# A change to a kernel

A Trainium2 kernel in Tile for eight cores. Each change is traced through the code before it is run; then its result is given, and at the end why.

## The inputs

From the reference program:

~~~python
kernel_name = 'mk_early_fusion_d1_tok_img1024_r4_20f143'
~~~

The reference program's inputs, by name, type and shape, before any split over the cores:

~~~text
x: bfloat16 [16, 256, 64, 2]
txt: bfloat16 [16, 128, 256]
L0_tok_log_dt: bfloat16 [256]
L0_tok_inv_A_real: bfloat16 [256, 64]
L0_tok_A_imag: bfloat16 [256, 64]
L0_tok_B_ri: bfloat16 [256, 64, 2]
L0_attn_rby: bfloat16 [3]
L0_attn_Wq: bfloat16 [256, 256]
L0_attn_bq: bfloat16 [256]
L0_attn_Wk: bfloat16 [256, 256]
L0_attn_bk: bfloat16 [256]
L0_attn_Wv: bfloat16 [256, 256]
L0_attn_bv: bfloat16 [256]
L0_attn_Wo: bfloat16 [256, 256]
L0_attn_bo: bfloat16 [256]
L0_attn_ln_gamma: bfloat16 [256]
L0_attn_ln_beta: bfloat16 [256]
L0_ffn_shared_up: bfloat16 [2, 128, 256]
L0_ffn_shared_down: bfloat16 [2, 256, 128]
L0_ffn_routed_up: bfloat16 [16, 128, 256]
L0_ffn_routed_down: bfloat16 [16, 256, 128]
L0_ffn_router_w: bfloat16 [16, 256]
~~~

## The kernel

This version passes the check below. Parts that the changes do not touch are left out, as marked.

~~~python
import math
import numpy as np
import concourse.bass as bass
import concourse.tile as tile
from concourse import mybir
from concourse.masks import make_identity
F32 = mybir.dt.float32
BF = mybir.dt.bfloat16
ACT = mybir.ActivationFunctionType
ALU = mybir.AluOpType
AX = mybir.AxisListType
ALL = ("core_a", "core_b", "hbm")
GROUPS = [list(range(8))]
S = 384
# ... lines 15 to 23 left out
def _pos_table():
# ... lines 25 to 31 left out
    t = pos[:, :, None] / den[None, None, :] / (2 * math.pi)
    return np.repeat(t, 2, axis=2).astype(np.float32)
MROW = np.zeros((128, 4), np.float32)
AMASK = np.where(np.arange(128) % 32 >= 16, 0x7FFF, 0xFFFF).astype(np.uint16).reshape(128, 1)
# ... lines 36 to 38 left out
def kernel(tc, ins, outs):
    nc = tc.nc
    out = outs[0]
    with (
        tc.sbuf_pool(name="const", bufs=1) as cp,
        tc.psum_pool(name="ps", bufs=2) as pp,
    ):
        with tc.sbuf_pool(name="early", bufs=1) as ep:
            st = _early(tc, nc, ins, cp, ep, pp)
        with tc.sbuf_pool(name="work", bufs=2, reuse_waits="tile") as wp:
            _late(tc, nc, out, cp, wp, pp, st)
def _early(tc, nc, ins, cp, ep, pp):
    V, A, G, T = nc.vector, nc.scalar, nc.gpsimd, nc.tensor
    def ps2(dtype=F32):
        if dtype == F32:
            return pp.tile([128, 2, 512], F32, tag="s", name="pss")
        return pp.tile([128, 2, 1024], BF, tag="s", name="psz")
    def psc():
        return pp.tile([128, 512], F32, tag="c", name="psc")
    def ps(dtype=F32):
        if dtype == F32:
            return pp.tile([128, 512], F32, tag="a", name="psa")
        return pp.tile([128, 1024], BF, tag="a", name="psb")
    idb = cp.tile([128, 128], BF, name="idb")
    make_identity(nc, idb[:])
    prm = ep.tile([16, 2, 128], BF, name="prm")
    nc.sync.dma_start(out=prm[:, 0, :], in_=ins["L0_tok_inv_A_real"][:, :].rearrange("(g h) n -> g (h n)", h=2))
    ldt = ep.tile([16, 2], BF, name="ldt")
    nc.sync.dma_start(out=ldt[:], in_=ins["L0_tok_log_dt"][:].rearrange("(g h) -> g h", h=2))
    nc.sync.dma_start(out=prm[:, 1, :], in_=ins["L0_tok_A_imag"][:, :].rearrange("(g h) n -> g (h n)", h=2))
    bri = ep.tile([16, 128, 2], BF, name="bri")
    nc.sync.dma_start(out=bri[:], in_=ins["L0_tok_B_ri"][:, :, :].rearrange("(g h) n r -> g (h n) r", h=2))
    ctn = ep.tile([128, 4, 128], BF, name="ctn")
    nc.sync.dma_start(out=ctn[:], in_=ins["x"][:, :, :, :].rearrange("c (m f) n r -> (c m) f (n r)", f=4))
    wrm = cp.tile([1, 2], F32, name="wrm")
    V.memset(wrm[:], 0.0)
    A.activation(wrm[:], wrm[:], ACT.Exp)
    wn = {}
    for nm in ("Wq", "Wk", "Wv", "Wo"):
        w = ep.tile([128, 2, 256], BF, name="n" + nm)
        nc.sync.dma_start(out=w[:], in_=ins["L0_attn_" + nm][:, :].rearrange("(o p) i -> p o i", p=128))
        wn[nm] = w
    bqn = ep.tile([8, 32], BF, name="bqn")
    nc.sync.dma_start(out=bqn[:], in_=ins["L0_attn_bq"][:].rearrange("(o d) -> o d", o=8))
    ams = cp.tile([128, 1], mybir.dt.uint16, name="ams")
    amsd = nc.inline_tensor(AMASK, name="amsd")
    nc.sync.dma_start(out=ams[:], in_=amsd[:, :])
    msk = cp.tile([128, 4], F32, name="msk")
    mskd = nc.inline_tensor(MROW, name="mskd")
    nc.sync.dma_start(out=msk[:], in_=mskd[:, :])
    rby = cp.tile([128, 3], BF, name="rby")
    nc.sync.dma_start(out=rby[:], in_=ins["L0_attn_rby"][:].partition_broadcast(128))
    t0 = ep.tile([128, 3, 256], F32, name="t0")
    post = nc.inline_tensor(_pos_table(), name="postab")
    nc.sync.dma_start(out=t0[:], in_=post[:, :, :])
    txt = cp.tile([128, 2, 256], BF, name="txt")
    nc.sync.dma_start(out=txt[:], in_=ins["txt"][:, :, :].rearrange("b p d -> p b d"))
    bc = {}
    for nm in ("bv", "bo", "ln_gamma", "ln_beta"):
        w = cp.tile([128, 256], BF, name="c" + nm)
        nc.sync.dma_start(out=w[:], in_=ins["L0_attn_" + nm][:].partition_broadcast(128))
        bc[nm] = w
    rwn = ep.tile([16, 256], BF, name="rwn")
    nc.sync.dma_start(out=rwn[:], in_=ins["L0_ffn_router_w"][:, :])
    upn = cp.tile([128, 18, 256], BF, name="upn")
    dnn = cp.tile([128, 18, 2, 128], BF, name="dnn")
    nc.sync.dma_start(out=upn[:, 0:2, :], in_=ins["L0_ffn_shared_up"][:, :, :].rearrange("r e h -> e r h"))
    nc.sync.dma_start(out=dnn[:, 0:2, :, :], in_=ins["L0_ffn_shared_down"][:, :, :].rearrange("r (u p) e -> p r u e", p=128))
    ruv = ins["L0_ffn_routed_up"][:, :, :].rearrange("r e h -> e r h")
    rdv = ins["L0_ffn_routed_down"][:, :, :].rearrange("r (u p) e -> p r u e", p=128)
    for q in range(4):
        nc.sync.dma_start(out=upn[:, 2 + 4 * q : 6 + 4 * q, :], in_=ruv[:, 4 * q : 4 * q + 4, :])
        nc.sync.dma_start(out=dnn[:, 2 + 4 * q : 6 + 4 * q, :, :], in_=rdv[:, 4 * q : 4 * q + 4, :, :])
    ldb = ep.tile([16, 2, 64], BF, name="ldb")
    G.tensor_copy(ldb[:], ldt[:].unsqueeze(2).to_broadcast([16, 2, 64]))
    pkp = ps2(BF)
    pin = [prm[:, 0, :], ldb[:].rearrange("g h n -> g (h n)"), prm[:, 1, :], bri[:, :, 0], bri[:, :, 1]]
    for i, ap in enumerate(pin):
        T.transpose(pkp[:, 0, 16 * i : 16 * i + 16], ap, idb[0:16, 0:16])
    pv = pkp[:, 0, 0:80].rearrange("p (a g) -> p a g", g=16)
    ex = ep.tile([128, 2, 16], F32, name="ex")
    A.activation(ex[:], pv[:, 0:2, :], ACT.Exp)
    B2 = ep.tile([128, 2, 16], F32, name="B2")
    A.mul(B2[:], pv[:, 3:5, :], 2.0)
    P = ep.tile([128, 2, 17, 16], F32, name="P")
    U = ep.tile([128, 2, 16], F32, name="U")
    sq = ep.tile([128, 2, 16], F32, name="sq")
    V.scalar_tensor_tensor(U[:, 0, :], ex[:, 0, :], -0.5, ex[:, 1, :], ALU.mult, ALU.mult)
    V.scalar_tensor_tensor(U[:, 1, :], pv[:, 2, :], 0.5, ex[:, 1, :], ALU.mult, ALU.mult)
    V.tensor_mul(sq[:], U[:], U[:])
    V.tensor_add(sq[:, 0, :], sq[:, 0, :], sq[:, 1, :])
    V.scalar_tensor_tensor(sq[:, 1, :], U[:, 0, :], -2.0, sq[:, 0, :], ALU.mult, ALU.add)
    V.tensor_scalar(sq[:, 1, :], sq[:, 1, :], 1.0, None, ALU.add)
    V.tensor_scalar(sq[:, 0, :], sq[:, 0, :], -1.0, 1.0, ALU.mult, ALU.add)
    V.reciprocal(sq[:, 1, :], sq[:, 1, :])
    V.tensor_mul(P[:, 0, 1, :], sq[:, 0, :], sq[:, 1, :])
    V.scalar_tensor_tensor(P[:, 1, 1, :], U[:, 1, :], 2.0, sq[:, 1, :], ALU.mult, ALU.mult)
    ctp = ps2(BF)
    cv = ctp[:].rearrange("p a f -> p (a f)")[:, 0:512].rearrange("p (r u f) -> p r u f", r=2, u=2)
    for r in range(2):
        for u in range(2):
            for h in range(2):
                T.transpose(cv[64 * h : 64 * h + 64, r, u, :], ctn[:, u * 2 + h, r::2], idb[:])
    ct = ep.tile([128, 16, 2, 16], BF, name="ct")
    for r in range(2):
        A.mul(
            ct[:, :, r, :].rearrange("p (m u) c -> p u m c", u=2),
            cv[:, r].rearrange("p u (c m) -> p u m c", c=16),
            1.0 - 2.0 * r,
        )
    Yb = ep.tile([128, 16, 2, 2, 4, 16], BF, name="Yb")
    G1 = ep.tile([128, 4, 16], F32, name="G1")
    G2 = ep.tile([128, 4, 2, 16], F32, name="G2")
    def products(eng, a, t):
        if t == 0:
            in1 = G1[:, a, :].unsqueeze(2).unsqueeze(3).to_broadcast([128, 16, 2, 16])
        else:
            in1 = G2[:, a].rearrange("p r g -> p g r").unsqueeze(3).to_broadcast([128, 16, 2, 16])
        return eng.tensor_mul(Yb[:, :, t, :, a, :], ct[:], in1)
    G.tensor_copy(G1[:, 0, :], B2[:, 0, :])
    G.tensor_copy(G2[:, 0, 1, :], B2[:, 1, :])
    G.tensor_scalar(G2[:, 0, 0, :], B2[:, 1, :], -1.0, None, ALU.mult)
    products(G, 0, 0)
    products(G, 0, 1)
    Pb = ep.tile([128, 2, 64, 16], BF, name="Pb")
    V.memset(Pb[:, 0, 0:1, :], 1.0)
# ... lines 165 to 171 stand in the diff
        zi = P[:, 1:2, n : n + 1, :].to_broadcast([128, 2, n, 16])
        V.tensor_mul(m1[:, :, 0:n, :], src, zr)
        V.tensor_mul(m2[:, :, 0:n, :], src, zi)
# ... lines 175 to 180 stand in the diff
    def zsq(o, z):
        q = zt[:, 0, 0]
        V.tensor_mul(q, z, z)
        V.scalar_tensor_tensor(o[:, 1, :], z[:, 0, :], 2.0, z[:, 1, :], ALU.mult, ALU.mult)
        V.tensor_sub(o[:, 0, :], q[:, 0, :], q[:, 1, :])
    def zmul(o, z, w, n):
        a, b_ = zt[:, 0, 0:n], zt[:, 1, 0:n]
        V.tensor_mul(a, z, w[:, 0:1, :].unsqueeze(1).to_broadcast([128, n, 2, 16]))
        V.tensor_mul(b_, z, w[:, 1:2, :].unsqueeze(1).to_broadcast([128, n, 2, 16]))
        V.tensor_sub(o[0], a[:, :, 0, :], b_[:, :, 1, :])
        V.tensor_add(o[1], a[:, :, 1, :], b_[:, :, 0, :])
    zsq(ZZ[:, 0], P[:, :, 16, :])
    zsq(ZZ[:, 1], ZZ[:, 0])
    zsq(ZZ[:, 2], ZZ[:, 1])
    zmul((ZZ[:, 3:4, 0, :], ZZ[:, 3:4, 1, :]), ZZ[:, 1:2], ZZ[:, 2], 1)
    zmul((G1[:, 1:4, :], G2[:, 1:4, 1, :]), ZZ[:, 1:4], B2[:], 3)
# ... lines 197 to 202 stand in the diff
    V.tensor_mul(b2[:], Pb[:, :, 1:32, :], z32[:, 1:2, :].unsqueeze(2).to_broadcast([128, 2, 31, 16]))
# ... lines 204 to 231 stand in the diff
        for c2 in range(2):
            for h in range(2):
                tot += cc.remote_dma_broadcast_einops(
                    hk[:, c2, h, :],
                    Ks[64 * h + c2 : 64 * h + 64 : 2].rearrange("p g b -> p (g b)"),
                    remote_sem=cc.sems[0],
                    rearrange="R (a S) (g b) -> S (R g) (a b)",
                    sizes={"a": 4, "g": 16, "b": 64},
# ... lines 240 to 263 stand in the diff
    gam = cp.tile([128, 256], F32, name="gam")
    G.tensor_scalar(gam[:], bc["ln_gamma"][:], scl[:, 3:4], None, ALU.mult)
    wT = {}
    for nm in ("Wk", "Wq"):
        w = cp.tile([128, 2, 16, 32], BF, name="t" + nm)
        if nm == "Wk":
            V.memset(w[:], 0.0)
        p = ps(BF)
        for o in range(2):
            for i in range(2):
                T.transpose(p[:, i * 256 + o * 128 : i * 256 + o * 128 + 128], wn[nm][:, o, i * 128 : i * 128 + 128], idb[:])
        for i in range(2):
            pv = p[:, i * 256 : i * 256 + 256].rearrange("p (h d) -> p h d", d=16)
            A.copy(w[:, i, :, 0:16], pv)
            if nm == "Wq":
                A.copy(w[:, i, :, 16:32], pv)
        wT[nm] = w
    for nm in ("Wv", "Wo"):
        w = cp.tile([128, 2, 256], BF, name="t" + nm)
        p = ps(BF)
        for o in range(2):
            for i in range(2):
                T.transpose(p[:, i * 256 + o * 128 : i * 256 + o * 128 + 128], wn[nm][:, o, i * 128 : i * 128 + 128], idb[:])
        A.copy(w[:].rearrange("p i o -> p (i o)"), p[:, 0:512])
        wT[nm] = w
    bq2 = ep.tile([8, 2, 2, 16], BF, name="bq2")
    G.tensor_copy(bq2[:], bqn[:].rearrange("o (h d) -> o h d", h=2).unsqueeze(2).to_broadcast([8, 2, 2, 16]))
    bcol = cp.tile([128, 4], F32, name="bcol")
    p = ps(BF)
    for u in range(2):
        T.transpose(p[64 * u : 64 * u + 64, 0:8], bq2[:].rearrange("o h r d -> o (h r d)"), idb[0:8, 0:8])
    for u in range(2):
        V.tensor_copy(bcol[64 * u : 64 * u + 64, :], p[64 * u : 64 * u + 64, u:8:2])
    onesb = cp.tile([128, 128], BF, name="onesb")
    V.memset(onesb[:], 1.0)
    hpw = cp.tile([128, 4], F32, name="hpw")
    G.memset(hpw[:, 0:3], -0.5)
    G.memset(hpw[:, 3:4], 0.5)
    wsq = ep.tile([128, 512], F32, name="wsq")
    wac = ep.tile([128, 1], F32, name="wac")
    wab = ep.tile([128, 1], BF, name="wab")
    cc1 = cp.tile([128, 1], F32, name="cc1")
    A.activation(wsq[:], wn["Wk"][:].rearrange("p o i -> p (o i)"), ACT.Square, accum_out=wac[:])
    V.tensor_scalar(wab[:], wac[:], 1.0 / 256.0, None, ALU.mult)
    p = ps()
    T.matmul(p[:, 0:1], lhsT=onesb[:], rhs=wab[:], start=True, stop=True)
    V.tensor_copy(cc1[:], p[:, 0:1])
    G.tensor_tensor(cc1[:], cc1[:], hpw[:, 3:4], ALU.pow)
    G.tensor_tensor(cc1[:], cc1[:], msk[:, 1:2], ALU.mult)
    rw = cp.tile([128, 2, 16], BF, name="rw")
    p = ps(BF)
    for i in range(2):
        T.transpose(p[:, 16 * i : 16 * i + 16], rwn[:, 128 * i : 128 * i + 128], idb[0:16, 0:16])
    V.tensor_copy(rw[:].rearrange("p i e -> p (i e)"), p[:, 0:32])
    sel = cp.tile([128, 16, 128], BF, name="sel")
    G.tensor_copy(sel[:], idb[:, 0:16].unsqueeze(2).to_broadcast([128, 16, 128]))
    return dict(
        txt=txt, hk=hk, pe=pe, pebo=pebo, bc=bc, scl=scl, gam=gam, wT=wT, bcol=bcol, cc1=cc1, rw=rw, upn=upn, dnn=dnn,
        idb=idb, onesb=onesb, hpw=hpw, msk=msk, ams=ams, sel=sel, ps=ps, ps2=ps2, psc=psc,
    )
def _late(tc, nc, out, cp, wp, pp, st_):
    V, A, G, T = nc.vector, nc.scalar, nc.gpsimd, nc.tensor
    txt, hk, pe, pebo, bc, scl, gam, wT, bcol, cc1, rw, upn, dnn, idb, onesb, hpw, msk, ams, sel, ps, ps2, psc = (
# ... lines 327 to 376 stand in the diff
                T.matmul(
                    kbp[:, g : g + 1],
                    lhsT=wT["Wk"][:, i, 4 * g : 4 * g + 4, :].rearrange("p h d -> p (h d)"),
                    rhs=xmb[:, i : i + 1],
                    start=(g == 0 and i == 0),
                    stop=(i == 1),
                    skip_group_check=True,
# ... lines 384 to 406 stand in the diff
                T.matmul(
# ... lines 408 to 414 stand in the diff
                ALU.mult,
# ... lines 416 to 423 stand in the diff
                sp = ps2()
                for d in range(2):
                    h = hp * 2 + d
# ... lines 427 to 434 stand in the diff
                V.reduce_max(mx[:, t, 2 * hp : 2 * hp + 2], sp[:, :, 0:S], axis=AX.X)
        ng = wp.tile([128, 3, 16], BF, name="ng", bufs=1)
        V.tensor_copy(ng[:], mx[:])
        np_ = ps(BF)
        for t in range(3):
            T.transpose(np_[0:16, t * 128 : t * 128 + 128], ng[:, t, :], idb[:])
# ... lines 441 to 650 stand in the diff
~~~

## The check

Each version is built for the chip and then run in the instruction-level simulator with its race detector on. The run must end, and the outputs must be finite and agree with the reference within bounds. A version can fail by a data race, a semaphore race, a deadlock, NaN or inf, wrong values, a read of memory that it has not written, or a refusal by the build. The simulator fills memory that was never written with NaN and refuses most reads of bytes that still belong to an earlier tile. Tile gives a tile its slot at its first write; tiles of one tag take their slots in the order in which the code first writes them, while other ready work may be reordered; a deadlock over slots is found when the kernel is built. The race detector takes semaphore waits and drains, with what follows from them, as order. Queue order serves between TensorE's matmuls and transposes, except in the row-tile case below; on another engine it does not order a compute instruction's write after an earlier compute instruction's read, whatever the distance. It also counts as data races, when nothing orders them, two engines on one PSUM bank and 32-partition quadrant, reads included; two matmuls from different row tiles of one tiling mode into one bank and quadrant; and two Pool instructions in which different Q7 cores both read or both write the same 16 partitions, the cores being counted from each operand's start partition. A wait on an engine's compute instruction covers its earlier compute instructions. Most reads of SBUF or PSUM bytes last written under another tensor's name are refused, padding included.

## Change 1, to the kernel above

~~~diff
--- before.py
+++ after.py
@@ -165,7 +165,7 @@
     V.memset(Pb[:, 1, 0:1, :], 0.0)
     m1 = ep.tile([128, 2, 16, 16], F32, name="m1")
     m2 = ep.tile([128, 2, 16, 16], F32, name="m2")
-    for k in range(5):
+    def level(k):
         n = 1 << k
         src = P[:, :, 1 : n + 1, :]
         zr = P[:, 0:1, n : n + 1, :].to_broadcast([128, 2, n, 16])
@@ -175,6 +175,8 @@
         dst = (P if n < 16 else Pb)[:, :, n + 1 : 2 * n + 1, :]
         V.tensor_sub(dst[:, 0], m1[:, 0, 0:n, :], m2[:, 1, 0:n, :])
         V.tensor_add(dst[:, 1], m1[:, 1, 0:n, :], m2[:, 0, 0:n, :])
+    for k in range(4):
+        level(k)
     A.copy(Pb[:, :, 1:17, :], P[:, :, 1:17, :])
     ZZ = ep.tile([128, 4, 2, 16], F32, name="ZZ")
     zt = ep.tile([128, 2, 3, 2, 16], F32, name="zt")
@@ -197,6 +199,7 @@
     V.tensor_scalar(G2[:, 1:4, 0, :], G2[:, 1:4, 1, :], -1.0, None, ALU.mult)
     z32 = ep.tile([128, 2, 16], BF, name="z32")
     V.tensor_copy(z32[:], ZZ[:, 0])
+    level(4)
     b1 = ep.tile([128, 2, 31, 16], BF, name="b1")
     b2 = ep.tile([128, 2, 31, 16], BF, name="b2")
     V.tensor_mul(b1[:], Pb[:, :, 1:32, :], z32[:, 0:1, :].unsqueeze(2).to_broadcast([128, 2, 31, 16]))
@@ -204,28 +207,33 @@
     V.tensor_sub(Pb[:, 0, 33:64], b1[:, 0], b2[:, 1])
     V.tensor_add(Pb[:, 1, 33:64], b1[:, 1], b2[:, 0])
     products(G, 1, 0)
-    products(V, 1, 1)
     products(V, 2, 0)
-    products(G, 2, 1)
     products(V, 3, 0)
+    products(G, 1, 1)
+    products(V, 2, 1)
     last = products(V, 3, 1)
     Ks = ep.tile([128, 16, 64], BF, name="Ks")
     kps = [ps2(), ps2()]
-    kvs = [k[:].rearrange("p a (g b) -> p (a g) b", b=64) for k in kps]
-    for u in range(2):
-        for g in range(8 * u, 8 * u + 8):
-            for q, (t, r, w) in enumerate(((0, 0, 0), (1, 1, 0), (0, 1, 1), (1, 0, 1))):
-                for h in range(2):
-                    r0 = 64 * h
-                    T.matmul(
-                        kvs[h][r0 : r0 + 64, g, :],
-                        lhsT=Yb[r0 : r0 + 64, g, t, r].rearrange("p a c -> p (a c)"),
-                        rhs=Pb[r0 : r0 + 64, w, :, g],
-                        start=(q == 0),
-                        stop=(q == 3),
-                    )
-        A.copy(Ks[0:64, 8 * u : 8 * u + 8], kvs[0][0:64, 8 * u : 8 * u + 8])
-        V.tensor_copy(Ks[64:128, 8 * u : 8 * u + 8], kvs[1][64:128, 8 * u : 8 * u + 8])
+    for t in range(2):
+        for u in range(2):
+            kv = kps[u][:].rearrange("p a (g b) -> p a g b", b=64)
+            for g in range(8):
+                for q, (t_, r, w) in enumerate(((0, 0, 0), (0, 1, 1), (1, 1, 0), (1, 0, 1))):
+                    if t_ != t:
+                        continue
+                    for h in range(2):
+                        r0 = 64 * h
+                        T.matmul(
+                            kv[r0 : r0 + 64, h, g, :],
+                            lhsT=Yb[r0 : r0 + 64, 8 * u + g, t, r].rearrange("p a c -> p (a c)"),
+                            rhs=Pb[r0 : r0 + 64, w, :, 8 * u + g],
+                            start=(q == 0 and g == 0),
+                            stop=(q == 3),
+                            skip_group_check=True,
+                        )
+            if t == 1:
+                A.copy(Ks[0:64, 8 * u : 8 * u + 8], kv[0:64, 0])
+                V.tensor_copy(Ks[64:128, 8 * u : 8 * u + 8], kv[64:128, 1])
     hk = cp.tile([128, 2, 2, 256], BF, name="hk")
     with tc.collective(replica_groups=GROUPS, shared_outs=[hk[:]], sems=1) as cc:
         tot = 0
@@ -240,24 +248,26 @@
                 ) or 16
         cc.wait_inc(cc.sems[0], tot, acquire=[hk[:]])
     scl = cp.tile([128, 8], F32, name="scl")
-    with tc.issue_after(last.ins):
-        V.tensor_scalar(scl[:, 0:1], rby[:, 2:3], 0.1 * math.sin(2.0 * math.pi * 0.25), 1.0, ALU.mult, ALU.add)
-        V.reciprocal(scl[:, 0:1], scl[:, 0:1])
-        V.tensor_scalar(scl[:, 1:2], rby[:, 0:1], 0.1, 1.0, ALU.mult, ALU.add)
-        V.scalar_tensor_tensor(scl[:, 2:3], rby[:, 1:2], 0.05, scl[:, 1:2], ALU.mult, ALU.add)
-        V.scalar_tensor_tensor(scl[:, 2:3], rby[:, 2:3], 0.15, scl[:, 2:3], ALU.mult, ALU.add)
-        V.tensor_scalar(scl[:, 2:3], scl[:, 2:3], 0.25, None, ALU.mult)
-        V.scalar_tensor_tensor(scl[:, 3:4], rby[:, 2:3], 0.05, scl[:, 1:2], ALU.mult, ALU.add)
-        V.tensor_scalar(scl[:, 4:5], rby[:, 1:2], 1e-6, 1e-5, ALU.mult, ALU.add)
-        V.tensor_scalar(scl[:, 5:6], rby[:, 2:3], 0.1 * math.sin(2.0 * math.pi * 0.5), 1.0, ALU.mult, ALU.add)
-        V.memset(scl[:, 6:7], 1e-5)
-        pe = cp.tile([128, 3, 256], F32, name="pe")
-        pebo = cp.tile([128, 3, 256], F32, name="pebo")
-        V.tensor_scalar(t0[:], t0[:], scl[:, 0:1], None, ALU.mult)
-        V.tensor_scalar(t0[:, :, 1::2], t0[:, :, 1::2], 0.25, None, ALU.add)
-        BIG = 12582912.0
-        V.tensor_scalar(pe[:], t0[:], BIG, BIG, ALU.add, ALU.subtract)
-        V.tensor_sub(t0[:], t0[:], pe[:])
+    G.tensor_scalar(scl[:, 0:1], rby[:, 2:3], 0.1 * math.sin(2.0 * math.pi * 0.25), 1.0, ALU.mult, ALU.add)
+    V.reciprocal(scl[:, 0:1], scl[:, 0:1])
+    G.tensor_scalar(scl[:, 1:2], rby[:, 0:1], 0.1, 1.0, ALU.mult, ALU.add)
+    G.tensor_scalar(scl[:, 7:8], rby[:, 1:2], 0.05, None, ALU.mult)
+    G.tensor_add(scl[:, 2:3], scl[:, 7:8], scl[:, 1:2])
+    G.tensor_scalar(scl[:, 7:8], rby[:, 2:3], 0.15, None, ALU.mult)
+    G.tensor_add(scl[:, 2:3], scl[:, 7:8], scl[:, 2:3])
+    G.tensor_scalar(scl[:, 2:3], scl[:, 2:3], 0.25, None, ALU.mult)
+    G.tensor_scalar(scl[:, 7:8], rby[:, 2:3], 0.05, None, ALU.mult)
+    G.tensor_add(scl[:, 3:4], scl[:, 7:8], scl[:, 1:2])
+    G.tensor_scalar(scl[:, 4:5], rby[:, 1:2], 1e-6, 1e-5, ALU.mult, ALU.add)
+    G.tensor_scalar(scl[:, 5:6], rby[:, 2:3], 0.1 * math.sin(2.0 * math.pi * 0.5), 1.0, ALU.mult, ALU.add)
+    G.memset(scl[:, 6:7], 1e-5)
+    pe = cp.tile([128, 3, 256], F32, name="pe")
+    pebo = cp.tile([128, 3, 256], F32, name="pebo")
+    G.tensor_scalar(t0[:], t0[:], scl[:, 0:1], None, ALU.mult)
+    G.tensor_scalar(t0[:, :, 1::2], t0[:, :, 1::2], 0.25, None, ALU.add)
+    BIG = 12582912.0
+    G.tensor_scalar(pe[:], t0[:], BIG, BIG, ALU.add, ALU.subtract)
+    G.tensor_sub(t0[:], t0[:], pe[:])
     A.activation(pe[:], t0[:], ACT.Sin, scale=6.283185)
     A.activation(wrm[:], wrm[:], ACT.Exp)
     G.tensor_add(pebo[:], pe[:], bc["bo"][:].unsqueeze(1).to_broadcast([128, 3, 256]))
@@ -327,50 +337,67 @@
         st_[k]
         for k in "txt hk pe pebo bc scl gam wT bcol cc1 rw upn dnn idb onesb hpw msk ams sel ps ps2 psc".split()
     )
-    QT = cp.tile([128, 4, 2 * S], BF, name="QT")
-    KT = cp.tile([128, 4, 2 * S], BF, name="KT")
-    Vp = cp.tile([128, 2, 3, 16, 17], BF, name="Vp")
-    V.memset(Vp[:, :, :, :, 16:17], 1.0)
-    xr = cp.tile([128, 2, 3, 256], F32, name="xr")
-    hb = cp.tile([128, 2, 3, 256], F32, name="hb")
-    h2 = cp.tile([128, 2, 3, 256], F32, name="h2")
+    QT = [cp.tile([128, 4, S], BF, name="QT%d" % b) for b in range(2)]
+    KT = [cp.tile([128, 4, S], BF, name="KT%d" % b) for b in range(2)]
+    Vp = [cp.tile([128, 3, 16, 17], BF, name="Vp%d" % b) for b in range(2)]
+    xr = [cp.tile([128, 3, 256], F32, name="xr%d" % b) for b in range(2)]
+    hb = [cp.tile([128, 3, 256], F32, name="hb%d" % b) for b in range(2)]
+    h2 = [cp.tile([128, 3, 256], F32, name="h2%d" % b) for b in range(2)]
+    xb1 = [cp.tile([128, 3, 256], BF, name="xb1%d" % b) for b in range(2)]
+    xT2 = [cp.tile([128, 2, S], BF, name="xT2%d" % b) for b in range(2)]
+    osb = [cp.tile([128, 3, 256], BF, name="osb%d" % b) for b in range(2)]
+    gB = [cp.tile([128, 16, S], BF, name="gB%d" % b) for b in range(2)]
+    gd = [nc.dram_tensor("gd%d" % b, [16, S], BF) for b in range(2)]
+    sums = cp.tile([128, 2, 3, 16], F32, name="sums")
     upT = cp.tile([128, 18, 2, 128], BF, name="upT")
     dnT = cp.tile([128, 18, 256], BF, name="dnT")
-    xb1 = cp.tile([128, 2, 3, 256], BF, name="xb1")
-    xT2 = cp.tile([128, 2, 2, S], BF, name="xT2")
-    gT = cp.tile([128, 2, S], BF, name="gT")
-    gp = cp.tile([128, 2, 3, 128], BF, name="gp")
-    V.memset(gp[:], 0.0)
-    osb = cp.tile([128, 2, 3, 256], BF, name="osb")
-    sums = cp.tile([128, 2, 2, 3, 8], F32, name="sums")
+    for b in range(2):
+        V.memset(Vp[b][:, :, :, 16:17], 1.0)
     def stats(src, eps, nm):
         st = wp.tile([128, 6], F32, name="st" + nm, bufs=4)
         mv = wp.tile([128, 2], F32, name="mv" + nm, bufs=4)
         rs = wp.tile([128, 1], F32, name="rs" + nm, bufs=4)
         V.bn_stats(st[:], src)
         V.bn_aggr(mv[:], st[:])
-        V.tensor_scalar(rs[:], mv[:, 1:2], eps, None, ALU.add)
-        G.tensor_tensor(rs[:], rs[:], hpw[:, 0:1], ALU.pow)
-        return mv, rs
+        pw = G.scalar_tensor_tensor(rs[:], mv[:, 1:2], eps, hpw[:, 0:1], ALU.add, ALU.pow)
+        return mv, rs, pw
+    xss = {}
     def ln1(b, t):
         src = txt[:, b, :] if t == 2 else hk[:, b, t, :]
-        mv, rs = stats(src, 1e-5, "a")
-        xs = wp.tile([128, 256], F32, name="xs", bufs=4)
+        mv, rs, pw = stats(src, 1e-5, "a")
+        xs = wp.tile([128, 256], F32, name="xs", bufs=6)
         V.tensor_scalar(xs[:], src, mv[:, 0:1], rs[:], ALU.subtract, ALU.mult)
-        V.tensor_add(xb1[:, b, t, :], xs[:], pe[:, t, :])
-        G.tensor_add(xr[:, b, t, :], xs[:], pebo[:, t, :])
-        G.tensor_add(hb[:, b, t, :], src, bc["ln_beta"][:])
+        V.tensor_add(xb1[b][:, t, :], xs[:], pe[:, t, :])
+        xss[b, t] = (xs, src)
+        return pw
+    def ln1_rest(b, t):
+        xs, src = xss[b, t]
+        G.tensor_add(xr[b][:, t, :], xs[:], pebo[:, t, :])
+        G.tensor_add(hb[b][:, t, :], src, bc["ln_beta"][:])
     def qkv(b):
-        cs = slice(b * S, b * S + S)
         xT = wp.tile([128, 2, S], BF, name="xT")
-        xm = wp.tile([128, 2], F32, name="xm")
         xmb = wp.tile([128, 2], BF, name="xmb")
+        xp = [ps(BF), ps(BF)]
+        for t in (2, 0, 1):
+            for i in range(2):
+                T.transpose(xp[i][:, t * 128 : t * 128 + 128], xb1[b][:, t, i * 128 : i * 128 + 128], idb[:])
+        if b == 0:
+            A.copy(xT[:, 0, :], xp[0][:, 0:S])
+        else:
+            V.tensor_copy(xT[:, 0, :], xp[0][:, 0:S])
+        V.tensor_copy(xT[:, 1, :], xp[1][:, 0:S])
+        xmp = ps()
         for i in range(2):
-            xp = ps(BF)
-            for t in (2, 0, 1):
-                T.transpose(xp[:, t * 128 : t * 128 + 128], xb1[:, b, t, i * 128 : i * 128 + 128], idb[:])
-            A.activation(xT[:, i, :], xp[:, 0:S], ACT.Copy, accum_out=xm[:, i : i + 1])
-        V.tensor_scalar(xmb[:], xm[:], -1.0 / S, None, ALU.mult)
+            for k, t in enumerate((2, 0, 1)):
+                T.matmul(
+                    xmp[:, i : i + 1],
+                    lhsT=xb1[b][:, t, i * 128 : i * 128 + 128],
+                    rhs=onesb[:, 0:1],
+                    start=(i == 0 and k == 0),
+                    stop=(k == 2),
+                    skip_group_check=True,
+                )
+        V.tensor_scalar(xmb[:], xmp[:, 0:2], -1.0 / S, None, ALU.mult)
         kbp = ps()
         for g in range(4):
             for i in range(2):
@@ -384,23 +411,30 @@
                 )
         kb = wp.tile([128, 4], F32, name="kb")
         V.tensor_scalar(kb[:], kbp[:, 0:4], cc1[:], None, ALU.add)
+        def proj(nm, g, p):
+            for i in range(2):
+                T.matmul(
+                    p,
+                    lhsT=wT[nm][:, i, 4 * g : 4 * g + 4, :].rearrange("p h d -> p (h d)"),
+                    rhs=xT[:, i, :],
+                    start=(i == 0),
+                    stop=(i == 1),
+                )
         for g in range(4):
-            for nm in ("Wk", "Wq"):
-                p = ps()
-                for i in range(2):
-                    T.matmul(
-                        p[:, 0:S],
-                        lhsT=wT[nm][:, i, 4 * g : 4 * g + 4, :].rearrange("p h d -> p (h d)"),
-                        rhs=xT[:, i, :],
-                        start=(i == 0),
-                        stop=(i == 1),
-                    )
-                if nm == "Wk":
-                    V.tensor_scalar(KT[:, g, cs], p[:, 0:S], kb[:, g : g + 1], scl[:, 2:3], ALU.add, ALU.mult)
-                else:
-                    A.activation(QT[:, g, cs], p[:, 0:S], ACT.Identity, bias=bcol[:, g : g + 1])
-                    qu = QT[:, g, cs].bitcast(mybir.dt.uint16)
-                    V.tensor_scalar(qu, qu, ams[:], None, ALU.bitwise_and)
+            if b == 0:
+                pq = ps2()
+                pk_, pq_ = pq[:, 0, 0:S], pq[:, 1, 0:S]
+            else:
+                pk_, pq_ = ps()[:, 0:S], ps()[:, 0:S]
+            proj("Wq", g, pq_)
+            proj("Wk", g, pk_)
+            if b == 0:
+                A.activation(QT[b][:, g, :], pq_, ACT.Identity, bias=bcol[:, g : g + 1])
+            else:
+                V.tensor_scalar(QT[b][:, g, :], pq_, bcol[:, g : g + 1], None, ALU.add)
+            qu = QT[b][:, g, :].bitcast(mybir.dt.uint16)
+            V.tensor_scalar(qu, qu, ams[:], None, ALU.bitwise_and)
+            V.tensor_scalar(KT[b][:, g, :], pk_, kb[:, g : g + 1], scl[:, 2:3], ALU.add, ALU.mult)
         for t in range(3):
             p = ps()
             for i in range(2):
@@ -408,7 +442,7 @@
                     p[:, 0:256], lhsT=xT[:, i, t * 128 : t * 128 + 128], rhs=wT["Wv"][:, i, :], start=(i == 0), stop=(i == 1)
                 )
             V.scalar_tensor_tensor(
-                Vp[:, b, t, :, 0:16],
+                Vp[b][:, t, :, 0:16],
                 p[:, 0:256].rearrange("p (h d) -> p h d", d=16),
                 scl[:, 5:6],
                 bc["bv"][:].rearrange("p (h d) -> p h d", d=16),
@@ -416,8 +450,7 @@
                 ALU.add,
             )
     def true_max(b):
-        cs = slice(b * S, b * S + S)
-        V.tensor_scalar(KT[:, :, cs], KT[:, :, cs], msk[:, 2:3], msk[:, 3:4], ALU.mult, ALU.add)
+        V.tensor_scalar(KT[b][:], KT[b][:], msk[:, 2:3], msk[:, 3:4], ALU.mult, ALU.add)
         mx = wp.tile([128, 3, 16], F32, name="mx", bufs=1)
         for t in range(3):
             for hp in range(8):
@@ -427,8 +460,8 @@
                     g, j = h // 4, h % 4
                     T.matmul(
                         sp[:, d, 0:S],
-                        lhsT=QT[32 * j : 32 * j + 16, g, b * S + t * 128 : b * S + t * 128 + 128],
-                        rhs=KT[32 * j : 32 * j + 16, g, cs],
+                        lhsT=QT[b][32 * j : 32 * j + 16, g, t * 128 : t * 128 + 128],
+                        rhs=KT[b][32 * j : 32 * j + 16, g, :],
                         start=True,
                         stop=True,
                     )
@@ -441,210 +474,239 @@
         ngT = wp.tile([16, S], BF, name="ngT", bufs=1)
         V.tensor_copy(ngT[:], np_[0:16, 0:S])
         for g in range(4):
-            nc.sync.dma_start(out=QT[16:128:32, g, cs], in_=ngT[4 * g : 4 * g + 4, :])
-    def attn(b, exact=False):
-        cs = slice(b * S, b * S + S)
+            nc.sync.dma_start(out=QT[b][16:128:32, g, :], in_=ngT[4 * g : 4 * g + 4, :])
+    def attn(b, exact=False, hooks=()):
         nr = 17 if exact else 32
         if exact:
             true_max(b)
-        OT = wp.tile([128, 2, S], BF, name="OT")
         acc = {}
-        def logits(g, t):
-            E = wp.tile([128, 4, S], BF, name="E", bufs=4)
-            for jp in range(2):
-                sp = ps2()
-                for d in range(2):
-                    j = jp * 2 + d
-                    T.matmul(
-                        sp[:, d, 0:S],
-                        lhsT=KT[32 * j : 32 * j + nr, g, b * S + t * 128 : b * S + t * 128 + 128],
-                        rhs=QT[32 * j : 32 * j + nr, g, cs],
-                        start=True,
-                        stop=True,
-                    )
-                A.activation(E[:, 2 * jp : 2 * jp + 2, :], sp[:, :, 0:S], ACT.Exp)
+        def logits(q, t, hp):
+            E = wp.tile([128, 2, 4, 128], BF, name="E", bufs=6)
+            sp = ps2()
+            for k in range(8):
+                g, j = 2 * hp + k // 4, k % 4
+                d, c = j % 2, 2 * (k // 4) + j // 2
+                T.matmul(
+                    sp[:, d, c * 128 : c * 128 + 128],
+                    lhsT=KT[b][32 * j : 32 * j + nr, g, t * 128 : t * 128 + 128],
+                    rhs=QT[b][32 * j : 32 * j + nr, g, q * 128 : q * 128 + 128],
+                    start=True,
+                    stop=True,
+                    skip_group_check=True,
+                )
+            A.activation(E[:].rearrange("p d c k -> p d (c k)"), sp[:], ACT.Exp)
             return E
-        def values(g, t, E):
-            u = g // 2
-            if g % 2 == 0 and t == 0:
-                acc[u] = psc()
-            av = acc[u][:, 0:408].rearrange("p (q h d) -> p q h d", q=3, h=8)
-            for j in range(4):
-                h = 4 * g + j
-                for q in range(3):
-                    T.matmul(
-                        av[:, q, h % 8, :],
-                        lhsT=E[:, j, q * 128 : q * 128 + 128],
-                        rhs=Vp[:, b, t, h, :],
-                        start=(g % 2 == 0 and t == 0 and j == 0 and q == 0),
-                        stop=(t == 2),
-                        skip_group_check=True,
-                    )
-            if g % 2 == 1 and t == 2:
-                V.tensor_copy(sums[:, b, u], av[:, :, :, 16])
-                rc = wp.tile([128, 3, 8], F32, name="rc")
-                V.reciprocal(rc[:], sums[:, b, u])
-                O = wp.tile([128, 3, 8, 16], BF, name="O")
-                V.tensor_mul(O[:], av[:, :, :, 0:16], rc[:].unsqueeze(3).to_broadcast([128, 3, 8, 16]))
+        def values(q, t, hp, E):
+            if t == 0 and hp == 0:
+                acc[q] = psc()
+            av = acc[q][:, 0:272].rearrange("p (h d) -> p h d", d=17)
+            for k in range(8):
+                j = k % 4
+                d, c = j % 2, 2 * (k // 4) + j // 2
+                h = 8 * hp + k
+                T.matmul(
+                    av[:, h, :],
+                    lhsT=E[:, d, c, :],
+                    rhs=Vp[b][:, t, h, :],
+                    start=(t == 0 and hp == 0 and k == 0),
+                    stop=(t == 2),
+                    skip_group_check=True,
+                )
+            if t == 2 and hp == 1:
+                V.tensor_copy(sums[:, b, q, :], av[:, :, 16])
+                rc = wp.tile([128, 16], F32, name="rc")
+                V.reciprocal(rc[:], sums[:, b, q, :])
+                O = wp.tile([128, 16, 16], BF, name="O")
+                V.tensor_mul(O[:], av[:, :, 0:16], rc[:].unsqueeze(2).to_broadcast([128, 16, 16]))
                 op = ps(BF)
-                for q in range(3):
-                    T.transpose(op[:, q * 128 : q * 128 + 128], O[:, q].rearrange("p h d -> p (h d)"), idb[:])
-                V.tensor_copy(OT[:, u, :], op[:, 0:S])
+                for u in range(2):
+                    T.transpose(op[:, u * 128 : u * 128 + 128], O[:, 8 * u : 8 * u + 8, :].rearrange("p h d -> p (h d)"), idb[:])
+                OT = wp.tile([128, 2, 128], BF, name="OT")
+                V.tensor_copy(OT[:].rearrange("p u q -> p (u q)"), op[:, 0:256])
+                post(b, q, OT)
         prev = None
-        for g in range(4):
+        for q in range(3):
             for t in range(3):
-                E = logits(g, t)
-                if prev is not None:
-                    values(*prev)
-                prev = (g, t, E)
+                for hp in range(2):
+                    E = logits(q, t, hp)
+                    if prev is not None:
+                        values(*prev)
+                        if prev[1] == 2 and prev[2] == 1 and len(hooks) > prev[0]:
+                            hooks[prev[0]]()
+                    prev = (q, t, hp, E)
         values(*prev)
-        return OT
-    def flag(b):
-        ok = wp.tile([128, 48], F32, name="ok")
-        cnt = wp.tile([128, 1], F32, name="cnt")
-        cntb = wp.tile([128, 1], BF, name="cntb")
-        fl = wp.tile([1, 1], mybir.dt.int32, name="fl")
-        sm = sums[:, b].rearrange("p u q h -> p (u q h)")
-        V.tensor_scalar(ok[:], sm, 1e-25, None, ALU.is_ge)
-        V.scalar_tensor_tensor(ok[:], sm, 1e32, ok[:], ALU.is_le, ALU.mult)
-        V.reduce_sum(cnt[:], ok[:], axis=AX.X)
-        V.tensor_copy(cntb[:], cnt[:])
+        if len(hooks) > 2:
+            hooks[2]()
+    def post(b, t, OT):
         p = ps()
-        T.matmul(p[0:1, 0:1], lhsT=onesb[:, 0:1], rhs=cntb[:], start=True, stop=True)
-        V.tensor_scalar(fl[:], p[0:1, 0:1], 128.0 * 48.0 - 0.5, None, ALU.is_lt)
-        return fl
-    def post(b, OT):
-        rp = psr = None
-        lg = wp.tile([128, 3, 20], F32, name="lg")
-        V.memset(lg[:, :, 16:20], -3e38)
-        xc = wp.tile([128, 3, 256], BF, name="xc")
-        for t in range(3):
-            p = ps()
-            y = wp.tile([128, 256], F32, name="y", bufs=3)
-            for i in range(2):
-                T.matmul(
-                    p[:, 0:256], lhsT=OT[:, i, t * 128 : t * 128 + 128], rhs=wT["Wo"][:, i, :], start=(i == 0), stop=(i == 1)
-                )
-            V.tensor_add(y[:], p[:, 0:256], xr[:, b, t, :])
-            mv, rs = stats(y[:], scl[:, 4:5], "b")
-            V.scalar_tensor_tensor(y[:], y[:], mv[:, 0:1], gam[:], ALU.subtract, ALU.mult)
-            V.scalar_tensor_tensor(h2[:, b, t, :], y[:], rs[:], hb[:, b, t, :], ALU.mult, ALU.add)
-            mv, rs = stats(h2[:, b, t, :], 1e-5, "c")
-            V.tensor_scalar(xc[:, t, :], h2[:, b, t, :], mv[:, 0:1], rs[:], ALU.subtract, ALU.mult)
+        y = wp.tile([128, 256], F32, name="y", bufs=3)
         for i in range(2):
-            xp = ps(BF)
-            for t in range(3):
-                T.transpose(xp[:, t * 128 : t * 128 + 128], xc[:, t, i * 128 : i * 128 + 128], idb[:])
-            V.tensor_copy(xT2[:, b, i, :], xp[:, 0:S])
+            T.matmul(p[:, 0:256], lhsT=OT[:, i, :], rhs=wT["Wo"][:, i, :], start=(i == 0), stop=(i == 1))
+        V.tensor_add(y[:], p[:, 0:256], xr[b][:, t, :])
+        mv, rs, _ = stats(y[:], scl[:, 4:5], "b")
+        V.scalar_tensor_tensor(y[:], y[:], mv[:, 0:1], gam[:], ALU.subtract, ALU.mult)
+        V.scalar_tensor_tensor(h2[b][:, t, :], y[:], rs[:], hb[b][:, t, :], ALU.mult, ALU.add)
+        mv, rs, _ = stats(h2[b][:, t, :], 1e-5, "c")
+        xc = wp.tile([128, 256], BF, name="xc")
+        V.tensor_scalar(xc[:], h2[b][:, t, :], mv[:, 0:1], rs[:], ALU.subtract, ALU.mult)
+        xp = ps(BF)
+        for i in range(2):
+            T.transpose(xp[:, i * 128 : i * 128 + 128], xc[:, i * 128 : i * 128 + 128], idb[:])
+        V.tensor_copy(xT2[b][:, :, t * 128 : t * 128 + 128], xp[:, 0:256].rearrange("p (i q) -> p i q", i=2))
+    def router(b, t0, t1):
+        n = t1 - t0
+        c0, c1 = t0 * 128, t1 * 128
         rp = ps()
-        for t in range(3):
+        for t in range(n):
             for i in range(2):
                 T.matmul(
                     rp[:, 16 * t : 16 * t + 16],
-                    lhsT=xT2[:, b, i, t * 128 : t * 128 + 128],
+                    lhsT=xT2[b][:, i, c0 + t * 128 : c0 + t * 128 + 128],
                     rhs=rw[:, i, :],
                     start=(t == 0 and i == 0),
                     stop=(i == 1),
                     skip_group_check=True,
                 )
-        V.tensor_copy(lg[:, :, 0:16], rp[:, 0:48].rearrange("p (t e) -> p t e", e=16))
+        lg = wp.tile([128, 3, 20], F32, name="lg")
+        V.memset(lg[:, :, 16:20], -3e38)
+        V.tensor_copy(lg[:, 0:n, 0:16], rp[:, 0 : 16 * n].rearrange("p (t e) -> p t e", e=16))
         m8 = wp.tile([128, 3, 8], F32, name="m8")
         rep = wp.tile([128, 3, 20], F32, name="rep")
         ex = wp.tile([128, 3, 16], F32, name="ex")
         dn = wp.tile([128, 3, 16], F32, name="dn")
         rm = wp.tile([128, 3], F32, name="rm")
-        for t in range(3):
+        gp = wp.tile([128, 3, 16], BF, name="gp")
+        for t in range(n):
             V.max(m8[:, t, :], lg[:, t, 0:16])
-        V.tensor_sub(ex[:], lg[:, :, 0:16], m8[:, :, 0:1].to_broadcast([128, 3, 16]))
-        A.activation(ex[:], ex[:], ACT.Tanh, scale=0.5)
-        V.memset(m8[:, :, 4:8], -3e38)
-        for t in range(3):
+        exn, dnn_ = ex[:, 0:n, :], dn[:, 0:n, :]
+        V.tensor_sub(exn, lg[:, 0:n, 0:16], m8[:, 0:n, 0:1].to_broadcast([128, n, 16]))
+        A.activation(exn, exn, ACT.Tanh, scale=0.5)
+        V.memset(m8[:, 0:n, 4:8], -3e38)
+        for t in range(n):
             V.match_replace(rep[:, t, :], m8[:, t, :], lg[:, t, :], 3e38)
-        V.tensor_tensor(rep[:, :, 0:16], rep[:, :, 0:16], lg[:, :, 0:16], ALU.not_equal)
-        V.tensor_scalar(dn[:], ex[:], -1.0, 1.0, ALU.mult, ALU.add)
-        V.reciprocal(dn[:], dn[:])
-        V.scalar_tensor_tensor(ex[:], ex[:], 1.0, dn[:], ALU.add, ALU.mult)
-        V.reduce_sum(rm[:], ex[:], axis=AX.X)
-        V.tensor_mul(ex[:], ex[:], rep[:, :, 0:16])
-        V.reciprocal(rm[:], rm[:])
-        V.tensor_mul(gp[:, b, :, 0:16], ex[:], rm[:].unsqueeze(2).to_broadcast([128, 3, 16]))
+        V.tensor_tensor(rep[:, 0:n, 0:16], rep[:, 0:n, 0:16], lg[:, 0:n, 0:16], ALU.not_equal)
+        V.tensor_scalar(dnn_, exn, -1.0, 1.0, ALU.mult, ALU.add)
+        V.reciprocal(dnn_, dnn_)
+        V.scalar_tensor_tensor(exn, exn, 1.0, dnn_, ALU.add, ALU.mult)
+        V.reduce_sum(rm[:, 0:n], exn, axis=AX.X)
+        V.tensor_mul(exn, exn, rep[:, 0:n, 0:16])
+        V.reciprocal(rm[:, 0:n], rm[:, 0:n])
+        V.tensor_mul(gp[:, 0:n, :], exn, rm[:, 0:n].unsqueeze(2).to_broadcast([128, n, 16]))
         gtp = ps(BF)
-        for t in range(3):
-            T.transpose(gtp[:, t * 128 : t * 128 + 128], gp[:, b, t, :], idb[:])
-        V.tensor_copy(gT[:, b, :], gtp[:, 0:S])
-    def moe(b):
-        fo = [psc(), psc()]
-        for ep in range(9):
+        for t in range(n):
+            T.transpose(gtp[0:16, t * 128 : t * 128 + 128], gp[:, t, :], idb[:])
+        gT = wp.tile([16, S], BF, name="gT")
+        V.tensor_copy(gT[:, c0:c1], gtp[0:16, 0 : n * 128])
+        nc.sync.dma_start(out=gd[b][:, c0:c1], in_=gT[:, c0:c1])
+        nc.sync.dma_start(out=gB[b][:, :, c0:c1], in_=gd[b][:, c0:c1].partition_broadcast(128))
+    def moe(b, t0, t1):
+        n = (t1 - t0) * 128
+        c0, c1 = t0 * 128, t1 * 128
+        per = {384: 2, 256: 4, 128: 8}[n]
+        fo = [psc() for _ in range((t1 - t0 + 1) // 2)]
+        for e in range(0, 18, per):
+            k = min(per, 18 - e)
             u = ps2()
-            for d in range(2):
-                for i in range(2):
-                    T.matmul(
-                        u[:, d, 0:S], lhsT=upT[:, 2 * ep + d, i, :], rhs=xT2[:, b, i, :], start=(i == 0), stop=(i == 1)
-                    )
-            ac = wp.tile([128, 2, S], BF, name="ac", bufs=4)
-            A.activation(ac[:], u[:, :, 0:S], ACT.Gelu)
-            if ep > 0:
+            for i in range(k):
+                if per == 2:
+                    o = u[:, i, 0:S]
+                else:
+                    o = u[:].rearrange("p a f -> p (a f)")[:, i * n : i * n + n]
                 for d in range(2):
-                    gb = ps()
-                    T.matmul(gb[:, 0:S], lhsT=sel[:, 2 * ep + d - 2, :], rhs=gT[:, b, :], start=True, stop=True)
-                    V.tensor_mul(ac[:, d, :], ac[:, d, :], gb[:, 0:S])
-            for d in range(2):
-                for t in range(3):
+                    T.matmul(o, lhsT=upT[:, e + i, d, :], rhs=xT2[b][:, d, c0:c1], start=(d == 0), stop=(d == 1), skip_group_check=True)
+            ac = wp.tile([128, 1024], BF, name="ac", bufs=4)
+            av = ac[:, 0 : k * n].rearrange("p (k c) -> p k c", c=n)
+            if per == 2:
+                A.activation(av, u[:, :, 0:S], ACT.Gelu)
+            else:
+                A.activation(ac[:, 0 : k * n], u[:].rearrange("p a f -> p (a f)")[:, 0 : k * n], ACT.Gelu)
+            i0 = max(0, 2 - e)
+            if i0 < k:
+                V.tensor_mul(av[:, i0:k], av[:, i0:k], gB[b][:, e + i0 - 2 : e + k - 2, c0:c1])
+            for i in range(k):
+                for t in range(t1 - t0):
                     T.matmul(
                         fo[t // 2][:, (t % 2) * 256 : (t % 2) * 256 + 256],
-                        lhsT=ac[:, d, t * 128 : t * 128 + 128],
-                        rhs=dnT[:, 2 * ep + d, :],
-                        start=(ep == 0 and d == 0 and t != 1),
-                        stop=(ep == 8 and d == 1),
+                        lhsT=av[:, i, t * 128 : t * 128 + 128],
+                        rhs=dnT[:, e + i, :],
+                        start=(e == 0 and i == 0 and t % 2 == 0),
+                        stop=(e + i == 17),
                         skip_group_check=True,
                     )
-        for t in range(3):
-            V.tensor_add(osb[:, b, t, :], fo[t // 2][:, (t % 2) * 256 : (t % 2) * 256 + 256], h2[:, b, t, :])
+        for t in range(t1 - t0):
+            V.tensor_add(osb[b][:, t0 + t, :], fo[t // 2][:, (t % 2) * 256 : (t % 2) * 256 + 256], h2[b][:, t0 + t, :])
     def expert_weights():
-        for e0 in range(0, 18, 4):
-            ne = min(4, 18 - e0)
+        k = 0
+        for e0 in range(0, 18, 2):
             for src, dst in ((upn, upT), (dnn, dnT)):
                 p = ps(BF)
-                for e in range(ne):
+                for e in range(2):
                     for i in range(2):
                         sv = src[:, e0 + e, i * 128 : i * 128 + 128] if src is upn else src[:, e0 + e, i, :]
                         T.transpose(p[:, (e * 2 + i) * 128 : (e * 2 + i + 1) * 128], sv, idb[:])
-                dv = dst[:, e0 : e0 + ne].rearrange("p e i f -> p (e i f)") if src is upn else dst[:, e0 : e0 + ne].rearrange("p e f -> p (e f)")
-                V.tensor_copy(dv, p[:, 0 : ne * 256])
+                dv = dst[:, e0 : e0 + 2]
+                dv = dv.rearrange("p e i f -> p (e i f)") if src is upn else dv.rearrange("p e f -> p (e f)")
+                A.copy(dv, p[:, 0:512])
     def send(b):
         ev = wp.tile([128, 8, 768], BF, name="ev")
         with tc.collective(replica_groups=GROUPS, shared_outs=[ev[:]], sems=1) as cc:
             cc.remote_dma_broadcast_einops(
-                ev[:], osb[:, b].rearrange("p t f -> p (t f)"), remote_sem=cc.sems[0], repeat="R p f -> S p R f"
+                ev[:], osb[b][:].rearrange("p t f -> p (t f)"), remote_sem=cc.sems[0], repeat="R p f -> S p R f"
             )
             cc.wait_inc(cc.sems[0], 16, acquire=[ev[:]])
-        ov = out[:, :, :].rearrange("(R c) s d -> R c s d", c=2)
-        for R in range(8):
-            nc.sync.dma_start(out=ov[R, b, 0:256, :].rearrange("(p t) d -> p (t d)", t=2), in_=ev[:, R, 0:512])
-            nc.sync.dma_start(out=ov[R, b, 256:384, :], in_=ev[:, R, 512:768])
-    def guard(b, fl):
-        rv = nc.values_load(fl[0:1, 0:1], min_val=0, max_val=1)
-        with tc.If(rv > 0):
-            post(b, attn(b, exact=True))
-            moe(b)
-    for b in range(2):
-        ln1(b, 2)
-    for t in range(2):
-        ln1(0, t)
+        ov = out[:, :, :].rearrange("(R c) s d -> c s R d", c=2)
+        for t in range(2):
+            nc.sync.dma_start(out=ov[b, t:256:2], in_=ev[:, :, t * 256 : t * 256 + 256])
+        nc.sync.dma_start(out=ov[b, 256:384], in_=ev[:, :, 512:768])
+    def flags():
+        ok = wp.tile([128, 96], F32, name="ok")
+        cnt = wp.tile([128, 1], F32, name="cnt")
+        cntb = wp.tile([128, 2], BF, name="cntb")
+        call = cp.tile([128, 8, 2], BF, name="call")
+        fl = cp.tile([1, 1], mybir.dt.int32, name="fl")
+        fs = cp.tile([1, 1], F32, name="fs")
+        sm = sums[:].rearrange("p b q h -> p (b q h)")
+        V.memset(cntb[:], 0.0)
+        V.tensor_scalar(ok[:], sm, 1e-25, None, ALU.is_ge)
+        V.scalar_tensor_tensor(ok[:], sm, 1e32, ok[:], ALU.is_le, ALU.mult)
+        V.reduce_sum(cnt[:], ok[:], axis=AX.X)
+        V.tensor_copy(cntb[:, 0:1], cnt[:])
+        with tc.collective(replica_groups=GROUPS, shared_outs=[call[:]], sems=1) as cc:
+            cc.remote_dma_broadcast_einops(call[:], cntb[:], remote_sem=cc.sems[0], repeat="R p f -> S p R f")
+            cc.wait_inc(cc.sems[0], 16, acquire=[call[:]])
+        p = ps()
+        T.matmul(p[0:1, 0:16], lhsT=onesb[:, 0:1], rhs=call[:].rearrange("p r f -> p (r f)"), start=True, stop=True)
+        V.reduce_sum(fs[:], p[0:1, 0:16], axis=AX.X)
+        V.tensor_scalar(fl[:], fs[:], 8.0 * 128.0 * 96.0 - 0.5, None, ALU.is_lt)
+        return fl
+    pws = [ln1(b, 2) for b in range(2)]
+    with tc.issue_after(pws[1].ins):
+        for b in range(2):
+            ln1_rest(b, 2)
+    expert_weights()
+    pws = [ln1(0, t) for t in range(2)]
+    with tc.issue_after(pws[1].ins):
+        for t in range(2):
+            ln1_rest(0, t)
     qkv(0)
-    for t in range(2):
-        ln1(1, t)
-    O0 = attn(0)
-    qkv(1)
-    expert_weights()
-    f0 = flag(0)
-    post(0, O0)
-    O1 = attn(1)
-    f1 = flag(1)
-    post(1, O1)
-    moe(0)
-    guard(0, f0)
+    def mid():
+        pws = [ln1(1, t) for t in range(2)]
+        with tc.issue_after(pws[1].ins):
+            for t in range(2):
+                ln1_rest(1, t)
+        qkv(1)
+    attn(0, hooks=(mid, lambda: None, lambda: router(0, 0, 3)))
+    attn(1, hooks=(lambda: None, lambda: router(1, 0, 2), lambda: router(1, 2, 3)))
+    fl = flags()
+    moe(0, 0, 3)
     send(0)
-    moe(1)
-    guard(1, f1)
+    moe(1, 0, 2)
+    moe(1, 2, 3)
     send(1)
+    rv = nc.values_load(fl[0:1, 0:1], min_val=0, max_val=1)
+    with tc.If(rv > 0):
+        for b in range(2):
+            attn(b, exact=True)
+            router(b, 0, 3)
+            moe(b, 0, 3)
+            send(b)
~~~

### Trace

1. The diff in order.
 - `level(k)`: levels 0 to 3 stay; level 4 (`P[16]` into `Pb[17:33]`, through m1/m2) moves below `z32`.
 - `products`: engines reshuffled between G and V. Kernel matmuls: `kps[u]`, tag "s", t outermost, `start=(q == 0 and g == 0)`.
 - `scl` (its `reciprocal` apart, which stays on V), `t0`, `pe`: moved from V to G, with column 7 as scratch.
 - `_late` tiles: split per batch; new `gB`, DRAM `gd`.
 - `stats`: Pool `scalar_tensor_tensor` with pow. `ln1_rest` under `issue_after`.
 - `qkv`: two `xp` tiles, `xmp` column sums, Q and K in one `ps2()` for b=0.
 - `attn`: logits of 8 heads into one `ps2()`, values per query block, hooks.
 - `post`, `router`, `moe`, `expert_weights`, `send`, `flags`, and the guard are rewritten.

2. Does `level(4)` arrive too late? k=3 has n=8 and writes P 9 to 16, so `zsq(ZZ[:, 0], P[:, :, 16, :])` has its input. Level 4 writes `Pb` 17 to 32; `A.copy` writes 1 to 16. `b1` reads 1 to 31 afterwards. All bytes are written first.

3. Can the kernel matmuls lose partial sums? For u=0, h=0: (t=0, g=0, q=0) has start and clears bank 0, quadrants 0 and 1. g=0, q=1 adds. g=1, q=0 finds clear bits and overwrites; g=7 does likewise. At t=1, q=2 and q=3 add. The Trainium skill's PSUM page describes exactly this use of one `first_mm` per bank with disjoint columns. `kps[0]` and `kps[1]` take the two "s" slots, first written in the order u=0, u=1. The row tiles are r0=0 and 64, but h=0 writes bank 0 and h=1 writes bank 1: `kv[r0 : r0 + 64, h, g, :]` keeps them apart. The four (t, r, w) triples are the old four in another order.

4. Pool operands: `scl`, `rby`, `t0`, `pe`, `mv`, `rs`, `hpw` are all SBUF, so no PSUM access arises. `scl[:, 7:8]` is written before each add that reads it. In `G.scalar_tensor_tensor(rs[:], mv[:, 1:2], eps, hpw[:, 0:1], ALU.add, ALU.pow)` the arithmetic is (var+eps)^-0.5, as before. Whether this form exists on Pool the Trainium skill does not say; it remains a build risk.

5. Space. The new large item is `gB`, 16·384·2 = 12288 B twice. Rough sum: const about 41 KiB before `_late`, about 86 KiB of `_late` tiles, about 64 KiB in work (E 12, ac 8, ev 24, xs 6, and the rest). That is about 191 KiB of 208, clear of the limit by more than 5 KiB.

6. `qkv`. `xp[0]` and `xp[1]` fill both "a" slots, each released by a copy that needs nothing later. `xmp`: start only at i=0, k=0; column 1 then overwrites on clear bits. For b=1, `pq_` is first written before `pk_`, both fit in two slots. For b=0, `pk_` is bank 0 and `pq_` is bank 1. All K=128 matmuls, so a single row tile. No fault.

7. `logits`, by hand. The tile is `sp = ps2()`, [128, 2, 512] F32, so `d` selects a bank. With hp=0:
 - k=0: g=0, j=0, d=0, c=0: bank 0, columns 0 to 127, operands from partitions 0 to 31.
 - k=1: j=1, d=1, c=0: bank 1, operands from partitions 32 to 63.
 - k=2: j=2, d=0, c=1: bank 0, columns 128 to 255, operands from partitions 64 to 95.
 - k=3: j=3, d=1, c=1: bank 1, operands from partitions 96 to 127.
 - k=4: g=1, j=0, d=0, c=2: bank 0, row tile 0 again.
 - k=7: j=3, d=1, c=3: bank 1, columns 384 to 511.
 
8. Is k=2 ordered after k=0? `lhsT=KT[b][32 * j : 32 * j + nr, g, ...]` with nr=32 puts k=0 on row tile 0 and k=2 on row tile 64 of the same 32-row mode. Both outputs span 128 partitions, all four quadrants, of bank 0. The columns are disjoint, but the conflict is by bank and quadrant. In the Trainium skill's PSUM page, different row tiles may not write the same bank at once, and software must order them; it reports error 1004 at four or more fp32 columns, and here there are 128. Tile gives two TensorE instructions only queue order, and queue order does not serve across row tiles.

9. Does some wait happen to lie between them? k=0, 1, 2 and 3 follow in one loop with no evacuation between; the only reader, `A.activation(E..., sp[:], ACT.Exp)`, comes after k=7. K and Q inputs for hp=0 are ready before or wait on V and A, not on k=0. A wait on another engine's projection work does not order k=2 behind k=0's completion. The removed code used `j = jp*2+d` with one matmul per bank, so each bank saw one row tile per tile lifetime. The pair is unordered, and repeats for j=1 with j=3, in every (q, t, hp) of both batches.

10. Remaining places. `values`: K=128, one bank per `psc()`, columns 0 to 271, start once; the bits work as in step 3. `moe` with n=256: four experts of 256 columns fill 1024, none crossing a bank; each start follows a completed group. n=128: e=0, 8, 16 with k=8, 8, 2, and `i0`=2 only for e=0, gate rows 0 to 5. `fo` for three tiles uses both "c" slots after attention frees them. `gd` is a raw DRAM tensor written then read by DMA; whether that pair is tracked is not shown. `send` inside `tc.If` is another builder unknown. `flags` compares against 8·128·96, matching 96 sums per partition; the zero column of `cntb` adds nothing.

11. Weighing. The arithmetic, slots and space hold. The possible refusals (Pool `scalar_tensor_tensor`, a collective in the `If`) rest on unstated builder rules. The logits matmuls from row tiles 0 and 64 into bank 0, and from 32 and 96 into bank 1, are unordered on every schedule, starting with the first `logits` call. The forecast is a PSUM bank conflict reported as a data race.

Verdict before the run: it fails with a data race (chance of passing: 5 in 100).

### Result

The version was refused by the build.

~~~text
ValueError: I-534: Engine Pool is invalid for TensorScalarPtr instruction. Must be DVE. A scalar_tensor_tensor runs only on the Vector engine (DVE), and the compiler refuses the program. Use nc.vector.scalar_tensor_tensor
~~~

## Trying a fix

The build refuses a `TensorScalarPtr` instruction on Pool, the form that `scalar_tensor_tensor` lowers to; it must be DVE. The printed call that does this is in `stats`: `pw = G.scalar_tensor_tensor(rs[:], mv[:, 1:2], eps, hpw[:, 0:1], ALU.add, ALU.pow)`. Change 1 put it in place of a V add and a Pool `tensor_tensor` with pow. Step 4 named it as a build risk only. Every other printed `scalar_tensor_tensor` is on V. The repair has to supply (var+eps)^-0.5 and keep `pw` a Pool instruction, because `issue_after(pws[1].ins)` orders Pool's `ln1_rest` by it; so the old pair returns. Steps 8 and 9 hold as well: `logits` writes each bank from two row tiles, unordered. Step `hp` should take heads j = 2*hp and 2*hp+1 of all four g, one row tile per bank, with `values` reading the same placement.

~~~diff
--- before.py
+++ after.py
@@ -360,5 +360,6 @@
         V.bn_stats(st[:], src)
         V.bn_aggr(mv[:], st[:])
-        pw = G.scalar_tensor_tensor(rs[:], mv[:, 1:2], eps, hpw[:, 0:1], ALU.add, ALU.pow)
+        V.tensor_scalar(rs[:], mv[:, 1:2], eps, None, ALU.add)
+        pw = G.tensor_tensor(rs[:], rs[:], hpw[:, 0:1], ALU.pow)
         return mv, rs, pw
     xss = {}
@@ -485,6 +486,6 @@
             sp = ps2()
             for k in range(8):
-                g, j = 2 * hp + k // 4, k % 4
-                d, c = j % 2, 2 * (k // 4) + j // 2
+                g, j = k // 2, 2 * hp + k % 2
+                d, c = k % 2, k // 2
                 T.matmul(
                     sp[:, d, c * 128 : c * 128 + 128],
@@ -502,7 +503,6 @@
             av = acc[q][:, 0:272].rearrange("p (h d) -> p h d", d=17)
             for k in range(8):
-                j = k % 4
-                d, c = j % 2, 2 * (k // 4) + j // 2
-                h = 8 * hp + k
+                d, c = k % 2, k // 2
+                h = 4 * c + 2 * hp + d
                 T.matmul(
                     av[:, h, :],
~~~

The pow form is the one that the passing kernel used. In `logits`, bank d now holds only row tile 32*(2*hp+d), in columns c*128 for c = g from 0 to 3. `values` covers heads 4c+2hp+d, all 16 over both steps, and its single start stays first. Tile sizes and slot counts are unchanged. What may still show is the ordering of the raw DRAM tensor `gd`, the second write of `out`, or the `send` inside the `If`. Chance of passing: 60 in 100.

The patched version passed the check.

The run confirms that the `stats` pair builds and that the version passes the check; it was not run on a chip. The patch cures the refusal; in `stats` the new V add is ordered before the pow that reads its result. The `logits` and `values` hunks were not run apart, so their need is not proven by a run. The fused form is given up, and the first `logits` call now reads heads of all four g, not of g=0 and g=1 alone.

## Why change 1 failed

The rule that decides the case comes from the message: a `scalar_tensor_tensor` runs only on the Vector engine. Where the operands lie plays no part, since `rs`, `mv` and `hpw` are all in SBUF. Before the change, `stats` kept within it by adding `eps` on V and leaving only the pow, a `tensor_tensor`, to Pool. The build gives no program, so nothing reaches a chip.

The trace in hindsight. Step 4 stopped short: it quoted the very line, checked memory and arithmetic, and left its legality on Pool as "a build risk". The false step is 11, which ranked that below a race and forecast a data race, although a refusal precedes any run. The printed code gave a strong hint: the older uses are on V, the old `stats` kept only the pow on G, and the new `scl` code splits each fused form for G.

Steps 7 to 9 describe a second fault, which no run showed, because the build stopped first and the patch mended both at once. The Trainium skill's PSUM page does not let different row tiles write one bank at the same time, and queue order does not serve there. In the patched version, with `g, j = k // 2, 2 * hp + k % 2`, each bank of one `sp` sees a single row tile. Step 11's "on every schedule" is untested.

Step 3's clearing and adding of partial sums stands in the patched version. Step 10's doubts about `gd` and step 11's about a collective in the `If` are closed as far as the check goes: the patched version keeps both and passes.

To carry over. When a change moves or fuses an instruction onto Pool, check that this instruction form exists on that engine before weighing any race, because a refusal by the build comes first. Other uses of the form in the same code, all on Vector or split in two for Pool, are the sign to look for.
